# A change to a kernel

A Trainium2 kernel in Tile for eight cores. Each change is traced through the code before it is run; then its result is given, and at the end why.

## The inputs

From the reference program:

~~~python
kernel_name = 'mk_prb_d1_jaxref_r2_63489b'
~~~

The reference program's inputs, by name, type and shape, before any split over the cores:

~~~text
L0_attn_x: bfloat16 [8, 1024, 512]
L0_attn_W_in: bfloat16 [512, 2048]
L0_attn_conv_w: bfloat16 [1024, 1, 4]
L0_attn_conv_b: bfloat16 [1024]
L0_attn_W_x: bfloat16 [1024, 33]
L0_attn_A_log: bfloat16 [1024, 16]
L0_attn_D_param: bfloat16 [1024]
L0_attn_dt_bias: bfloat16 [1024]
L0_attn_W_out: bfloat16 [1024, 512]
L0_ffn_w_gate: bfloat16 [1408, 512]
L0_ffn_w_up: bfloat16 [1408, 512]
L0_ffn_w_down: bfloat16 [512, 1408]
~~~

## The kernel

This version passes the check below.

~~~python
import numpy as np
import concourse.bass as bass
from concourse import mybir
from concourse.libnrt import (
    PhysicalAddress,
    get_dma_mask_from_physical,
    logical_to_physical_core_id,
)
dt = mybir.dt
BF, F32, I32, U16 = dt.bfloat16, dt.float32, dt.int32, dt.uint16
AF = mybir.ActivationFunctionType
ALU = mybir.AluOpType
AX = mybir.AxisListType
GROUPS = [list(range(8))]
CORES = ("core_a", "core_b", "hbm")
MAGIC = 1.5 * 2.0**22
TIE = 1.0 - 2.0**-21
def input_shard_spec():
    return {
        "L0_attn_x": (CORES, None, None),
        "L0_ffn_w_gate": (CORES, None),
        "L0_ffn_w_up": (CORES, None),
        "L0_ffn_w_down": (CORES, None),
    }
def kernel(tc, ins, outs):
    nc = tc.nc
    out = outs[0]
    T, DM, DI, NS, NI = 1024, 512, 1024, 16, 1408
    KD = DI // 128
    KM = DM // 128
    TT = T // 128
    CH = 512
    CHUNKS = [(0, 512), (512, 256), (768, 256)]
    SG = 4
    JB = 88
    x_d = ins["L0_attn_x"]
    cD = nc.dram_tensor("c_rows", [NS, T], BF)
    zD = nc.dram_tensor("z_rows", [128, KD, T], BF)
    xcD = nc.dram_tensor("xc_rows", [128, KD, T], BF)
    ident_d = nc.inline_tensor(np.eye(128, dtype=np.float32), name="ident_f32")
    v, act, pool_e, pe, sp = nc.vector, nc.scalar, nc.gpsimd, nc.tensor, nc.sync
    with (
        tc.sbuf_pool(name="const", bufs=1) as cp,
        tc.psum_pool(name="ps", bufs=1) as pp,
    ):
        def bank(tag, dtype=F32, shape=None):
            bufs = {"g": 3, "bu": 3, "y": 2}[tag]
            if shape is None:
                shape = [128, 512] if dtype == F32 else [128, 1024]
            return pp.tile(shape, dtype, tag=tag, bufs=bufs, name="ps_" + tag)
        rot = [0]
        def anybank(dtype=F32, shape=None):
            rot[0] += 1
            return bank(["bu", "y", "bu", "y", "bu"][rot[0] % 5], dtype, shape)
        ident = cp.tile([128, 128], BF, name="ident")
        pool_e.dma_start(out=ident[:], in_=ident_d[:])
        alog = cp.tile([128, KD * NS], BF, name="alog")
        Aneg = cp.tile([128, KD * NS], F32, name="Aneg")
        cb_b = cp.tile([128, KD], BF, name="cb_b")
        cbias = cp.tile([128, KD], F32, name="cbias")
        dp_b = cp.tile([128, KD], BF, name="dp_b")
        db_b = cp.tile([128, KD], BF, name="db_b")
        dbias = cp.tile([128, KD], F32, name="dbias")
        cw_b = cp.tile([128, KD, 4], BF, name="cw_b")
        wx = cp.tile([128, KD, 33], BF, name="wx")
        diagD = cp.tile([128, KD, 128], BF, name="diagD")
        state = cp.tile([128, KD * NS], F32, name="state")
        xqT = cp.tile([128, KM, T], BF, name="xqT")
        dtt = cp.tile([128, KD, T], BF, name="dtt")
        uT = cp.tile([128, TT, DI], BF, name="uT")
        uTv = uT[:].rearrange("p t (k q) -> p t k q", k=KD)
        Bt = cp.tile([128, TT, NS], F32, name="Bt")
        mine = cp.tile([128, 2112], BF, name="mine")
        def make_diag_b(c0, n, g):
            d = cp.tile([128, CH // 128, SG, 128], BF, name="dB", bufs=NS // SG)
            for t in range(n // 128):
                for s in range(SG):
                    scal = Bt[:, c0 // 128 + t, g * SG + s : g * SG + s + 1]
                    if c0 == 0:
                        v.tensor_scalar(d[:, t, s, :], ident[:], scal, None, ALU.mult)
                    else:
                        act.activation(d[:, t, s, :], ident[:], AF.Copy, scale=scal)
            return d
        def load_c(c0, n, g):
            b = cp.tile([128, SG, CH], BF, name="cB", bufs=NS // SG)
            sp.dma_start(out=b[:, :, 0:n], in_=cD[g * SG : g * SG + SG, c0 : c0 + n].partition_broadcast(128))
            return b
        with tc.sbuf_pool(name="front", bufs=1) as fp:
            xin = fp.tile([128, TT, DM], BF, name="xin")
            for h in range(2):
                sp.dma_start(
                    out=xin[:, 4 * h : 4 * h + 4, :],
                    in_=x_d[0, 512 * h : 512 * h + 512, :].rearrange("(a p) f -> p a f", p=128),
                )
            win_d = ins["L0_attn_W_in"].rearrange("(k p) n -> p k n", p=128)
            winx = fp.tile([128, KM, DI], BF, name="win")
            act.dma_start(out=winx[:], in_=win_d[:, :, 0:DI])
            sp.dma_start(out=cw_b[:], in_=ins["L0_attn_conv_w"].rearrange("(p k) o c -> p k (o c)", k=KD))
            sp.dma_start(out=cb_b[:], in_=ins["L0_attn_conv_b"].rearrange("(p k) -> p k", k=KD))
            sp.dma_start(out=db_b[:], in_=ins["L0_attn_dt_bias"].rearrange("(p k) -> p k", k=KD))
            sp.dma_start(out=dp_b[:], in_=ins["L0_attn_D_param"].rearrange("(p k) -> p k", k=KD))
            sp.dma_start(out=wx[:], in_=ins["L0_attn_W_x"].rearrange("(p k) s -> p k s", k=KD))
            wgu = fp.tile([88, 4, DM], BF, name="wgu")
            sp.dma_start(out=wgu[:, 0:2, :], in_=ins["L0_ffn_w_gate"].rearrange("(e p) f -> p e f", p=88))
            sp.dma_start(out=wgu[:, 2:4, :], in_=ins["L0_ffn_w_up"].rearrange("(e p) f -> p e f", p=88))
            wd = fp.tile([64, NI], BF, name="wd")
            sp.dma_start(out=wd[:], in_=ins["L0_ffn_w_down"][:, :])
            sp.dma_start(out=alog[:], in_=ins["L0_attn_A_log"].rearrange("(p k) s -> p (k s)", k=KD))
            xnT = fp.tile([128, KM, T], BF, name="xnT")
            stats = fp.tile([128, TT, 6], F32, name="stats")
            mv = fp.tile([128, TT, 2], F32, name="mv")
            rstd = fp.tile([128, TT], F32, name="rstd")
            nmr = fp.tile([128, TT], F32, name="nmr")
            xq_scale = fp.tile([128, TT, 32], F32, name="xq_scale")
            xq_rinv = fp.tile([128, TT, 32], F32, name="xq_rinv")
            eps = fp.tile([128, 1], F32, name="eps")
            v.memset(eps[:], 1e-5)
            for h in range(2):
                hs = slice(4 * h, 4 * h + 4)
                for t in range(4 * h, 4 * h + 4):
                    v.bn_stats(stats[:, t, :], xin[:, t, :])
                    v.bn_aggr(mv[:, t, :], stats[:, t, :])
                act.activation(rstd[:, hs], mv[:, hs, 1], AF.Sqrt, bias=eps[:])
                v.reciprocal(rstd[:, hs], rstd[:, hs])
                v.scalar_tensor_tensor(nmr[:, hs], mv[:, hs, 0], -1.0, rstd[:, hs], ALU.mult, ALU.mult)
                for t in range(4 * h, 4 * h + 4):
                    xnb = fp.tile([128, DM], BF, name="xnb", bufs=2)
                    act.activation(xnb[:], xin[:, t, :], AF.Identity, scale=rstd[:, t : t + 1], bias=nmr[:, t : t + 1])
                    tp = bank("g", BF, [128, KM, 128])
                    for k in range(KM):
                        pe.transpose(tp[:, k, :], xnb[:, 128 * k : 128 * k + 128], ident[:])
                    v.tensor_copy(xnT[:, :, 128 * t : 128 * t + 128], tp[:])
            v.tensor_copy(cbias[:], cb_b[:])
            v.tensor_copy(dbias[:], db_b[:])
            wxr = fp.tile([128, KD, 128], BF, name="wxr")
            v.tensor_copy(wxr[:], wx[:, :, 32:33].to_broadcast([128, KD, 128]))
            xc = fp.tile([128, KD, T], BF, name="xc")
            wxv = winx[:].rearrange("p m (q k) -> p m k q", k=KD)
            for k in range(KD):
                cwd = fp.tile([128, 4, 128], BF, name="cwd", bufs=2)
                pool_e.tensor_tensor(
                    cwd[:],
                    ident[:].unsqueeze(1).to_broadcast([128, 4, 128]),
                    cw_b[:, k].unsqueeze(2).to_broadcast([128, 4, 128]),
                    ALU.mult,
                )
                xbp = fp.tile([128, T + 4], BF, name="xbp", bufs=3)
                v.memset(xbp[:, 0:4], 0.0)
                for c in range(2):
                    ps = anybank()
                    for m in range(KM):
                        pe.matmul(ps[:], wxv[:, m, k, :], xnT[:, m, 512 * c : 512 * c + 512], start=(m == 0), stop=(m == KM - 1))
                    (act.copy if c else v.tensor_copy)(xbp[:, 4 + c * 512 : 516 + c * 512], ps[:])
                    ps2 = anybank()
                    for j in range(4):
                        pe.matmul(ps2[:], cwd[:, j, :], xbp[:, 1 + j + c * 512 : 513 + j + c * 512], start=(j == 0), stop=(j == 3))
                    act.activation(xc[:, k, 512 * c : 512 * c + 512], ps2[:], AF.Silu, bias=cbias[:, k : k + 1])
            def quant32(src, dst, nb, P, e_eng, tg, nbuf):
                s3 = src.rearrange("p (b j) -> p b j", j=16)
                t3 = lambda a: a.rearrange("p (b j) -> p b j", j=16)
                scale = fp.tile([128, 32], F32, name=tg + "q_s", bufs=2)[0:P, 0:nb]
                rinv = fp.tile([128, 32], F32, name=tg + "q_r", bufs=2)[0:P, 0:nb]
                va = fp.tile([128, 512], F32, name=tg + "q_v", bufs=nbuf)[0:P, 0 : nb * 16]
                ma = fp.tile([128, 512], F32, name=tg + "q_m", bufs=nbuf)[0:P, 0 : nb * 16]
                v.tensor_reduce(scale, s3, axis=AX.X, op=ALU.max, apply_absolute_value=True)
                v.tensor_scalar(scale, scale, 1.0 / 6.0, 1e-12, ALU.mult, ALU.max)
                v.reciprocal(rinv, scale)
                v.tensor_scalar(rinv, rinv, TIE, None, ALU.mult)
                e_eng.tensor_tensor(t3(va), s3, rinv.unsqueeze(2).to_broadcast([P, nb, 16]), ALU.mult)
                v.tensor_scalar(ma.bitcast(I32), va.bitcast(I32), 0x7F800000, None, ALU.bitwise_and)
                v.tensor_scalar(ma, ma, 1.0, MAGIC, ALU.max, ALU.mult)
                e_eng.tensor_tensor(va, va, ma, ALU.add)
                e_eng.tensor_tensor(va, va, ma, ALU.subtract)
                e_eng.tensor_tensor(dst, t3(va), scale.unsqueeze(2).to_broadcast([P, nb, 16]), ALU.mult)
            mgu = mine[:, 0:1408].rearrange("p (k m j b) -> p k m j b", k=KM, m=2, j=16)
            for m in range(2):
                wq = []
                for e in range(2):
                    wgq = fp.tile([88, DM], BF, name="wgq", bufs=2)
                    quant32(wgu[:, 2 * m + e, :], wgq[:].rearrange("p (b j) -> p b j", j=16), 32, 88, v, "w", 1)
                    wq.append(wgq)
                tp = bank("g", BF, [128, KM, 2, 88])
                for k in range(KM):
                    for e in range(2):
                        pe.transpose(tp[:, k, e, :], wq[e][:, 128 * k : 128 * k + 128], ident[0:88, 0:88])
                for k in range(KM):
                    v.tensor_copy(
                        mgu[:, k, m].rearrange("p j b -> p b j"),
                        tp[:, k].rearrange("p e q -> p (e q)").rearrange("p (b j) -> p b j", j=16),
                    )
            wdq = fp.tile([64, 16, JB], BF, name="wdq")
            for b0 in range(0, JB, 32):
                nb = min(32, JB - b0)
                quant32(wd[:, 16 * b0 : 16 * (b0 + nb)], wdq[:, :, b0 : b0 + nb].rearrange("p j b -> p b j"), nb, 64, v, "w", 1)
            wdqf = wdq[:].rearrange("p j b -> p (j b)")
            tp = bank("g", BF, [128, 11, 64])
            for q in range(11):
                pe.transpose(tp[:, q, :], wdqf[:, 128 * q : 128 * q + 128], ident[0:64, 0:64])
            v.tensor_copy(mine[:, 1408:2112].rearrange("p (q n) -> p q n", n=64), tp[:])
            for t in range(TT):
                xnf = fp.tile([128, DM], F32, name="xnf", bufs=2)
                act.activation(xnf[:], xin[:, t, :], AF.Identity, scale=rstd[:, t : t + 1], bias=nmr[:, t : t + 1])
                xq = fp.tile([128, DM], BF, name="xq", bufs=2)
                quant32(xnf[:], xq[:].rearrange("p (b j) -> p b j", j=16), 32, 128, pool_e, "x", 2)
                tp = bank("g", BF, [128, KM, 128])
                for k in range(KM):
                    pe.transpose(tp[:, k, :], xq[:, 128 * k : 128 * k + 128], ident[:])
                act.copy(xqT[:, :, 128 * t : 128 * t + 128], tp[:])
            for c in range(2):
                cs = slice(c * 512, c * 512 + 512)
                ps = anybank()
                for k in range(KD):
                    pe.matmul(ps[:], wxr[:, k, :], xc[:, k, cs], start=(k == 0), stop=(k == KD - 1))
                for k in range(KD):
                    act.activation(dtt[:, k, cs], ps[:], AF.Softplus, bias=dbias[:, k : k + 1])
                for t in range(c * 4, c * 4 + 4):
                    psb = anybank()
                    for k in range(KD):
                        pe.matmul(psb[:, 0:NS], xc[:, k, 128 * t : 128 * t + 128], wx[:, k, 0:NS], start=(k == 0), stop=(k == KD - 1))
                    v.tensor_copy(Bt[:, t, :], psb[:, 0:NS])
                psc = anybank()
                for k in range(KD):
                    pe.matmul(psc[0:NS, :], wx[:, k, NS : 2 * NS], xc[:, k, cs], start=(k == 0), stop=(k == KD - 1))
                crow = fp.tile([NS, 512], BF, name="crow", bufs=2)
                v.tensor_copy(crow[:], psc[0:NS, :])
                sp.dma_start(out=cD[:, cs], in_=crow[:])
                for k in range(KD):
                    u = fp.tile([128, 512], BF, name="u", bufs=2)
                    v.tensor_tensor(u[:], dtt[:, k, cs], xc[:, k, cs], ALU.mult)
                    tp = anybank(BF, [128, 4, 128])
                    for t in range(4):
                        pe.transpose(tp[:, t, :], u[:, 128 * t : 128 * t + 128], ident[:])
                    (act.copy if k % 2 else v.tensor_copy)(uTv[:, c * 4 : c * 4 + 4, k, :], tp[:])
                if c == 0:
                    act.activation(Aneg[:], alog[:], AF.Exp)
                    v.tensor_scalar(Aneg[:], Aneg[:], -1.0, None, ALU.mult)
                    dB0 = [make_diag_b(0, CHUNKS[0][1], g) for g in range(NS // SG)]
            sp.dma_start(out=xcD[:, :, :], in_=xc[:])
            pool_e.tensor_tensor(
                diagD[:],
                ident[:].unsqueeze(1).to_broadcast([128, KD, 128]),
                dp_b[:].unsqueeze(2).to_broadcast([128, KD, 128]),
                ALU.mult,
            )
            winz = fp.tile([128, KM, DI], BF, name="win")
            sp.dma_start(out=winz[:], in_=win_d[:, :, DI:])
            wzv = winz[:].rearrange("p m (q k) -> p m k q", k=KD)
            for c in range(2):
                cs = slice(c * 512, c * 512 + 512)
                for h in range(2):
                    zt = fp.tile([128, 4, 512], BF, name="zraw", bufs=1)
                    for k in range(4 * h, 4 * h + 4):
                        ps = bank("y")
                        for m in range(KM):
                            pe.matmul(ps[:], wzv[:, m, k, :], xnT[:, m, cs], start=(m == 0), stop=(m == KM - 1))
                        act.copy(zt[:, k - 4 * h, :], ps[:])
                    act.activation(zt[:], zt[:], AF.Silu)
                    sp.dma_start(out=zD[:, 4 * h : 4 * h + 4, cs], in_=zt[:])
        with tc.sbuf_pool(name="main", bufs=1, reuse_waits="tile") as mp:
            every = mp.tile([128, 8, 2112], BF, name="every", tag="big")
            wout = mp.tile([128, KD, DM], BF, name="wout")
            sp.dma_start(out=wout[:], in_=ins["L0_attn_W_out"].rearrange("(p k) n -> p k n", k=KD))
            with tc.collective(replica_groups=GROUPS, shared_outs=[every[:]], sems=1) as cc:
                cc.remote_dma_broadcast_einops(every[:], mine[:], remote_sem=cc.sems[0], repeat="R p f -> S p R f")
                cc.wait_inc(cc.sems[0], 16, acquire=[every[:]])
            ev_gu = every[:, :, 0:1408].rearrange("p r (k m j b) -> p k m j r b", k=KM, m=2, j=16)
            ev_d = every[:, :, 1408:2112].rearrange("p r (q n) -> p q r n", n=64)
            ffnx = mp.tile([128, TT, DM], F32, name="ffnx")
            def ffn_a(t):
                ts_ = slice(128 * t, 128 * t + 128)
                hg = mp.tile([128, NI], BF, name="hg", bufs=1)
                hu = mp.tile([128, NI], BF, name="hu", bufs=1)
                for jg in range(4):
                    for m, dst in ((0, hg), (1, hu)):
                        ps = bank("g")
                        for k in range(KM):
                            pe.matmul(ps[:, 0:352], xqT[:, k, ts_], ev_gu[:, k, m, 4 * jg : 4 * jg + 4], start=(k == 0), stop=(k == KM - 1))
                        act.copy(dst[:, 352 * jg : 352 * jg + 352], ps[:, 0:352])
                act.activation(hg[:], hg[:], AF.Silu)
                hb = mp.tile([128, NI], BF, name="hb", bufs=1)
                v.tensor_tensor(hb[:], hg[:], hu[:], ALU.mult)
                return hb
            def ffn_b(t, hb):
                m1 = mp.tile([128, 704], BF, name="m1", bufs=1)
                m2 = mp.tile([128, 352], BF, name="m2", bufs=1)
                ha = mp.tile([128, NI], BF, name="hm", bufs=1)
                v.tensor_scalar(ha[:].bitcast(U16), hb[:].bitcast(U16), 0x7FFF, None, ALU.bitwise_and)
                v.tensor_tensor(m1[:], ha[:, 0:704], ha[:, 704:], ALU.max)
                v.tensor_tensor(m2[:], m1[:, 0:352], m1[:, 352:], ALU.max)
                v.tensor_tensor(m1[:, 0:176], m2[:, 0:176], m2[:, 176:], ALU.max)
                v.tensor_tensor(m2[:, 0:88], m1[:, 0:88], m1[:, 88:176], ALU.max)
                sc = mp.tile([128, 2, JB], F32, name="sc", bufs=2)
                scb = mp.tile([128, 2, JB], BF, name="scb", bufs=2)
                v.tensor_scalar(sc[:, 0], m2[:, 0:88], 1.0 / 6.0, 1e-12, ALU.mult, ALU.max)
                v.reciprocal(sc[:, 1], sc[:, 0])
                v.tensor_copy(scb[:], sc[:])
                j3 = lambda a: a.rearrange("p (j b) -> p j b", b=JB)
                hv = mp.tile([128, NI], BF, name="hv", bufs=1)
                hm = mp.tile([128, NI], BF, name="hm", bufs=1)
                v.tensor_tensor(j3(hv[:]), j3(hb[:]), scb[:, 1].unsqueeze(1).to_broadcast([128, 16, JB]), ALU.mult)
                v.tensor_scalar(hm[:].bitcast(U16), hv[:].bitcast(U16), 0x7F80, None, ALU.bitwise_and)
                v.tensor_scalar(hm[:], hm[:], 1.0, 96.0, ALU.max, ALU.mult)
                pool_e.tensor_tensor(hv[:], hv[:], hm[:], ALU.add)
                pool_e.tensor_tensor(hv[:], hv[:], hm[:], ALU.subtract)
                v.tensor_tensor(j3(hv[:]), j3(hv[:]), scb[:, 0].unsqueeze(1).to_broadcast([128, 16, JB]), ALU.mult)
                hT = mp.tile([128, 11, 128], BF, name="hT", bufs=1)
                for q0, q1 in ((0, 6), (6, 11)):
                    tp = bank("g", BF, [128, 6, 128])
                    for q in range(q0, q1):
                        pe.transpose(tp[:, q - q0, :], hv[:, 128 * q : 128 * q + 128], ident[:])
                    act.copy(hT[:, q0:q1, :], tp[:, 0 : q1 - q0, :])
                xr = mp.tile([128, DM], BF, name="xr", bufs=2)
                sp.dma_start(out=xr[:], in_=x_d[0, 128 * t : 128 * t + 128, :])
                po = bank("g")
                for q in range(11):
                    pe.matmul(po[:], hT[:, q, :], ev_d[:, q], start=(q == 0), stop=False)
                pe.matmul(po[:], ident[:], xr[:], start=False, stop=True)
                act.copy(ffnx[:, t, :], po[:])
            hbs = {}
            for ci, (c0, n) in enumerate(CHUNKS):
                cs = slice(c0, c0 + n)
                nt, T0 = n // 128, c0 // 128
                last = ci == len(CHUNKS) - 1
                dB = dB0 if ci == 0 else [make_diag_b(c0, n, g) for g in range(NS // SG)]
                cB = [load_c(c0, n, g) for g in range(NS // SG)]
                yg = mp.tile([128, KD, CH], BF, name="yg", bufs=1)
                for k in range(KD):
                    zt = cp.tile([128, CH], BF, name="ztl", bufs=2)
                    sp.dma_start(out=zt[:, 0:n], in_=zD[:, k, cs])
                    xt = cp.tile([128, CH], BF, name="xtl", bufs=2)
                    sp.dma_start(out=xt[:, 0:n], in_=xcD[:, k, cs])
                    yp = bank("y")
                    pe.matmul(yp[:, 0:n], diagD[:, k, :], xt[:, 0:n], start=True, stop=False)
                    for g in range(NS // SG):
                        hh = cp.tile([128, SG, CH], BF, name="hh", bufs=4)
                        for si in range(SG):
                            s = g * SG + si
                            col = k * NS + s
                            dA = cp.tile([128, CH], BF, name="dA", bufs=6)
                            act.activation(dA[:, 0:n], dtt[:, k, cs], AF.Exp, scale=Aneg[:, col : col + 1])
                            bu = bank("bu")
                            for t in range(nt):
                                pe.matmul(bu[:, 128 * t : 128 * t + 128], uTv[:, T0 + t, k, :], dB[g][:, t, si, :], start=True, stop=True)
                            v.tensor_tensor_scan(
                                hh[:, si, 0:n], dA[:, 0:n], bu[:, 0:n],
                                0.0 if ci == 0 else state[:, col : col + 1], ALU.mult, ALU.add,
                            )
                        if not last:
                            act.copy(state[:, k * NS + g * SG : k * NS + g * SG + SG], hh[:, :, n - 1])
                        pool_e.tensor_tensor(hh[:, :, 0:n], hh[:, :, 0:n], cB[g][:, :, 0:n], ALU.mult)
                        for si in range(SG):
                            pe.matmul(yp[:, 0:n], ident[:], hh[:, si, 0:n], start=False, stop=(g == NS // SG - 1 and si == SG - 1))
                    v.tensor_tensor(yg[:, k, 0:n], yp[:, 0:n], zt[:, 0:n], ALU.mult)
                    if ci == 0:
                        ffn_b(k, ffn_a(k))
                ob = mp.tile([128, CH // 128, DM], BF, name="ob", bufs=1)
                for t in range(nt):
                    po = bank("g")
                    for k in range(KD):
                        pe.matmul(po[:], yg[:, k, 128 * t : 128 * t + 128], wout[:, k, :], start=(k == 0), stop=(k == KD - 1))
                    v.tensor_tensor(ob[:, t, :], po[:], ffnx[:, T0 + t, :], ALU.add)
                gath = mp.tile([128, 8, CH // 128, DM], BF, name="gath", tag="big")
                with tc.collective(replica_groups=GROUPS, shared_outs=[gath[:]], sems=1, stream=f"out{ci}") as cc:
                    for arm in tc.SwitchCoreId([mybir.EngineType.Pool], n=128):
                        r = arm.logical % 8
                        root = logical_to_physical_core_id(arm.logical - r, arm.node_id_4)
                        rpa = PhysicalAddress.from_phys(root, node_id=arm.node_id_4)
                        if r:
                            cc.remote_dma(
                                gath[:, r, 0:nt], ob[:, 0:nt], remote_sem=cc.sems[0], pid=rpa.pnc, routing_id=rpa.rid,
                                dma_engine_mask=get_dma_mask_from_physical(int(arm) % 128, root),
                            )
                        else:
                            cc.wait_entry_barrier(synchronizes=[gath[:]])
                            m = 0
                            for q in range(1, 8):
                                qp = logical_to_physical_core_id(arm.logical + q, arm.node_id_4)
                                m += bin(get_dma_mask_from_physical(qp, root)).count("1")
                            cc.wait_inc(cc.sems[0], m, acquire=[gath[:]])
                pid = nc.sync.partition_id()
                o_v = out[:, cs, :].rearrange("r (t p) f -> r p t f", p=128)
                sp.dma_start(out=o_v[0], in_=ob[:, 0:nt])
                for r in range(1, 8):
                    sp.dma_start(out=o_v[r], in_=gath[:, r, 0:nt], cond=(pid < 1))
~~~

## The check

Each version is built for the chip and then run in the instruction-level simulator with its race detector on. The run must end, and the outputs must be finite and agree with the reference within bounds. A version can fail by a data race, a semaphore race, a deadlock, NaN or inf, wrong values, a read of memory that it has not written, or a refusal by the build. The simulator fills memory that was never written with NaN and refuses most reads of bytes that still belong to an earlier tile. Tile gives a tile its slot at its first write; tiles of one tag take their slots in the order in which the code first writes them, while other ready work may be reordered; a deadlock over slots is found when the kernel is built. The race detector takes semaphore waits and drains, with what follows from them, as order. Queue order serves between TensorE's matmuls and transposes, except in the row-tile case below; on another engine it does not order a compute instruction's write after an earlier compute instruction's read, whatever the distance. It also counts as data races, when nothing orders them, two engines on one PSUM bank and 32-partition quadrant, reads included; two matmuls from different row tiles of one tiling mode into one bank and quadrant; and two Pool instructions in which different Q7 cores both read or both write the same 16 partitions, the cores being counted from each operand's start partition. A wait on an engine's compute instruction covers its earlier compute instructions. Most reads of SBUF or PSUM bytes last written under another tensor's name are refused, padding included.

## Change 1, to the kernel above

~~~diff
--- before.py
+++ after.py
@@ -1,3 +1,4 @@
+import bisect
 import numpy as np
 import concourse.bass as bass
 from concourse import mybir
@@ -206,56 +207,59 @@
                 for k in range(KM):
                     pe.transpose(tp[:, k, :], xq[:, 128 * k : 128 * k + 128], ident[:])
                 act.copy(xqT[:, :, 128 * t : 128 * t + 128], tp[:])
+            ps_dt = []
             for c in range(2):
                 cs = slice(c * 512, c * 512 + 512)
-                ps = anybank()
+                ps = bank("y")
+                ps_dt.append(ps)
                 for k in range(KD):
                     pe.matmul(ps[:], wxr[:, k, :], xc[:, k, cs], start=(k == 0), stop=(k == KD - 1))
-                for k in range(KD):
-                    act.activation(dtt[:, k, cs], ps[:], AF.Softplus, bias=dbias[:, k : k + 1])
-                for t in range(c * 4, c * 4 + 4):
-                    psb = anybank()
+                psb = bank("bu")
+                for t in range(4):
                     for k in range(KD):
-                        pe.matmul(psb[:, 0:NS], xc[:, k, 128 * t : 128 * t + 128], wx[:, k, 0:NS], start=(k == 0), stop=(k == KD - 1))
-                    v.tensor_copy(Bt[:, t, :], psb[:, 0:NS])
-                psc = anybank()
+                        pe.matmul(psb[:, NS * t : NS * t + NS], xc[:, k, 512 * c + 128 * t : 512 * c + 128 * t + 128], wx[:, k, 0:NS], start=(k == 0), stop=(k == KD - 1))
+                v.tensor_copy(Bt[:, 4 * c : 4 * c + 4, :], psb[:, 0 : 4 * NS].rearrange("p (t s) -> p t s", s=NS))
+                psc = bank("bu")
                 for k in range(KD):
                     pe.matmul(psc[0:NS, :], wx[:, k, NS : 2 * NS], xc[:, k, cs], start=(k == 0), stop=(k == KD - 1))
                 crow = fp.tile([NS, 512], BF, name="crow", bufs=2)
                 v.tensor_copy(crow[:], psc[0:NS, :])
                 sp.dma_start(out=cD[:, cs], in_=crow[:])
+                if c == 0:
+                    dB0 = [make_diag_b(0, CHUNKS[0][1], g) for g in range(NS // SG)]
+            sp.dma_start(out=xcD[:, :, :], in_=xc[:])
+            winz = fp.tile([128, KM, DI], BF, name="win")
+            sp.dma_start(out=winz[:], in_=win_d[:, :, DI:])
+            wzv = winz[:].rearrange("p m (q k) -> p m k q", k=KD)
+            for c in range(2):
+                cs = slice(c * 512, c * 512 + 512)
+                for h in range(2):
+                    zt = fp.tile([128, 4, 512], BF, name="zs", bufs=2)
+                    for k in range(4 * h, 4 * h + 4):
+                        ps = bank("bu")
+                        for m in range(KM):
+                            pe.matmul(ps[:], wzv[:, m, k, :], xnT[:, m, cs], start=(m == 0), stop=(m == KM - 1))
+                        act.activation(zt[:, k - 4 * h, :], ps[:], AF.Silu)
+                    sp.dma_start(out=zD[:, 4 * h : 4 * h + 4, cs], in_=zt[:])
+            for c in range(2):
+                cs = slice(c * 512, c * 512 + 512)
+                for k in range(KD):
+                    act.activation(dtt[:, k, cs], ps_dt[c][:], AF.Softplus, bias=dbias[:, k : k + 1])
                 for k in range(KD):
                     u = fp.tile([128, 512], BF, name="u", bufs=2)
                     v.tensor_tensor(u[:], dtt[:, k, cs], xc[:, k, cs], ALU.mult)
-                    tp = anybank(BF, [128, 4, 128])
+                    tp = bank("bu", BF, [128, 4, 128])
                     for t in range(4):
                         pe.transpose(tp[:, t, :], u[:, 128 * t : 128 * t + 128], ident[:])
-                    (act.copy if k % 2 else v.tensor_copy)(uTv[:, c * 4 : c * 4 + 4, k, :], tp[:])
-                if c == 0:
-                    act.activation(Aneg[:], alog[:], AF.Exp)
-                    v.tensor_scalar(Aneg[:], Aneg[:], -1.0, None, ALU.mult)
-                    dB0 = [make_diag_b(0, CHUNKS[0][1], g) for g in range(NS // SG)]
-            sp.dma_start(out=xcD[:, :, :], in_=xc[:])
+                    v.tensor_copy(uTv[:, c * 4 : c * 4 + 4, k, :], tp[:])
+            act.activation(Aneg[:], alog[:], AF.Exp)
+            v.tensor_scalar(Aneg[:], Aneg[:], -1.0, None, ALU.mult)
             pool_e.tensor_tensor(
                 diagD[:],
                 ident[:].unsqueeze(1).to_broadcast([128, KD, 128]),
                 dp_b[:].unsqueeze(2).to_broadcast([128, KD, 128]),
                 ALU.mult,
             )
-            winz = fp.tile([128, KM, DI], BF, name="win")
-            sp.dma_start(out=winz[:], in_=win_d[:, :, DI:])
-            wzv = winz[:].rearrange("p m (q k) -> p m k q", k=KD)
-            for c in range(2):
-                cs = slice(c * 512, c * 512 + 512)
-                for h in range(2):
-                    zt = fp.tile([128, 4, 512], BF, name="zraw", bufs=1)
-                    for k in range(4 * h, 4 * h + 4):
-                        ps = bank("y")
-                        for m in range(KM):
-                            pe.matmul(ps[:], wzv[:, m, k, :], xnT[:, m, cs], start=(m == 0), stop=(m == KM - 1))
-                        act.copy(zt[:, k - 4 * h, :], ps[:])
-                    act.activation(zt[:], zt[:], AF.Silu)
-                    sp.dma_start(out=zD[:, 4 * h : 4 * h + 4, cs], in_=zt[:])
         with tc.sbuf_pool(name="main", bufs=1, reuse_waits="tile") as mp:
             every = mp.tile([128, 8, 2112], BF, name="every", tag="big")
             wout = mp.tile([128, KD, DM], BF, name="wout")
@@ -266,99 +270,170 @@
             ev_gu = every[:, :, 0:1408].rearrange("p r (k m j b) -> p k m j r b", k=KM, m=2, j=16)
             ev_d = every[:, :, 1408:2112].rearrange("p r (q n) -> p q r n", n=64)
             ffnx = mp.tile([128, TT, DM], F32, name="ffnx")
-            def ffn_a(t):
-                ts_ = slice(128 * t, 128 * t + 128)
-                hg = mp.tile([128, NI], BF, name="hg", bufs=1)
-                hu = mp.tile([128, NI], BF, name="hu", bufs=1)
-                for jg in range(4):
-                    for m, dst in ((0, hg), (1, hu)):
-                        ps = bank("g")
-                        for k in range(KM):
-                            pe.matmul(ps[:, 0:352], xqT[:, k, ts_], ev_gu[:, k, m, 4 * jg : 4 * jg + 4], start=(k == 0), stop=(k == KM - 1))
-                        act.copy(dst[:, 352 * jg : 352 * jg + 352], ps[:, 0:352])
-                act.activation(hg[:], hg[:], AF.Silu)
-                hb = mp.tile([128, NI], BF, name="hb", bufs=1)
-                v.tensor_tensor(hb[:], hg[:], hu[:], ALU.mult)
-                return hb
-            def ffn_b(t, hb):
-                m1 = mp.tile([128, 704], BF, name="m1", bufs=1)
+            NG = NS // SG
+            slots = [(ci, k, g, si) for ci in range(len(CHUNKS)) for k in range(KD) for g in range(NG) for si in range(SG)]
+            PER = KD * NS
+            SLOT_US = {512: 1.5, 256: 0.62, 128: 0.34}
+            stime = [0.0]
+            for ci, _, _, _ in slots:
+                stime.append(stime[-1] + SLOT_US[CHUNKS[ci][1]])
+            events = {}
+            def at(slot, fn):
+                events.setdefault(max(slot, 0), []).append(fn)
+            def at_us(t, fn):
+                at(min(bisect.bisect_left(stime, t), len(slots) + 40), fn)
+            dBs = {(0, g): dB0[g] for g in range(NG)}
+            cBs, dAs, bus, hhs, yps, xts, zts, ygs, obs = {}, {}, {}, {}, {}, {}, {}, {}, {}
+            ffn_t = {}
+            def ctx(ci):
+                c0, n = CHUNKS[ci]
+                return c0, n, slice(c0, c0 + n), n // 128, c0 // 128
+            def do_exp(j):
+                ci, k, g, si = slots[j]
+                c0, n, cs, nt, T0 = ctx(ci)
+                col = k * NS + g * SG + si
+                dA = cp.tile([128, CH], BF, name="dA", bufs=8)
+                act.activation(dA[:, 0:n], dtt[:, k, cs], AF.Exp, scale=Aneg[:, col : col + 1])
+                dAs[j] = dA
+            def do_bu(j):
+                ci, k, g, si = slots[j]
+                c0, n, cs, nt, T0 = ctx(ci)
+                bu = bank("bu")
+                for t in range(nt):
+                    pe.matmul(bu[:, 128 * t : 128 * t + 128], uTv[:, T0 + t, k, :], dBs[ci, g][:, t, si, :], start=True, stop=True)
+                bus[j] = bu
+            def do_scan(j):
+                ci, k, g, si = slots[j]
+                c0, n, cs, nt, T0 = ctx(ci)
+                col = k * NS + g * SG + si
+                if si == 0:
+                    hhs[j // SG] = cp.tile([128, SG, CH], BF, name="hh", bufs=4)
+                v.tensor_tensor_scan(
+                    hhs[j // SG][:, si, 0:n], dAs.pop(j)[:, 0:n], bus.pop(j)[:, 0:n],
+                    0.0 if ci == 0 else state[:, col : col + 1], ALU.mult, ALU.add,
+                )
+            def do_hc(G):
+                ci, k, g, _ = slots[G * SG]
+                c0, n, cs, nt, T0 = ctx(ci)
+                hh = hhs[G]
+                if ci + 1 < len(CHUNKS):
+                    pool_e.tensor_copy(state[:, k * NS + g * SG : k * NS + g * SG + SG], hh[:, :, n - 1])
+                final = G >= len(slots) // SG - 2
+                (v if final else pool_e).tensor_tensor(hh[:, :, 0:n], hh[:, :, 0:n], cBs[ci, g][:, :, 0:n], ALU.mult)
+            def do_yacc(G, si):
+                ci, k, g, _ = slots[G * SG]
+                c0, n, cs, nt, T0 = ctx(ci)
+                if g == 0 and si == 0:
+                    yps[ci, k] = bank("y")
+                    pe.matmul(yps[ci, k][:, 0:n], diagD[:, k, :], xts.pop((ci, k))[:, 0:n], start=True, stop=False)
+                pe.matmul(yps[ci, k][:, 0:n], ident[:], hhs[G][:, si, 0:n], start=False, stop=(g == NG - 1 and si == SG - 1))
+                if si == SG - 1:
+                    hhs.pop(G)
+            def do_yg(ci, k):
+                c0, n, cs, nt, T0 = ctx(ci)
+                if k == 0:
+                    ygs[ci] = mp.tile([128, KD, CH], BF, name="yg", bufs=1)
+                v.tensor_tensor(ygs[ci][:, k, 0:n], yps.pop((ci, k))[:, 0:n], zts.pop((ci, k))[:, 0:n], ALU.mult)
+            def do_loads(ci, k):
+                c0, n, cs, nt, T0 = ctx(ci)
+                zts[ci, k] = cp.tile([128, CH], BF, name="ztl", bufs=2)
+                sp.dma_start(out=zts[ci, k][:, 0:n], in_=zD[:, k, cs])
+                xts[ci, k] = cp.tile([128, CH], BF, name="xtl", bufs=2)
+                sp.dma_start(out=xts[ci, k][:, 0:n], in_=xcD[:, k, cs])
+            def ffn_mm(t, u):
+                jg, m = u // 2, u % 2
+                if u == 0:
+                    ffn_t[t] = {
+                        "h0": mp.tile([128, NI], BF, name="hg", bufs=2),
+                        "h1": mp.tile([128, NI], BF, name="hu", bufs=2),
+                    }
+                ps = bank("g")
+                for k in range(KM):
+                    pe.matmul(ps[:, 0:352], xqT[:, k, 128 * t : 128 * t + 128], ev_gu[:, k, m, 4 * jg : 4 * jg + 4], start=(k == 0), stop=(k == KM - 1))
+                ffn_t[t]["ps", u] = ps
+            def ffn_ev(t, u):
+                jg, m = u // 2, u % 2
+                act.copy(ffn_t[t][f"h{m}"][:, 352 * jg : 352 * jg + 352], ffn_t[t].pop(("ps", u))[:, 0:352])
+            def ffn_silu(t):
+                act.activation(ffn_t[t]["h0"][:], ffn_t[t]["h0"][:], AF.Silu)
+            def ffn_q1(t):
+                d = ffn_t[t]
+                hb = d["hb"] = mp.tile([128, NI], BF, name="hb", bufs=1)
+                v.tensor_tensor(hb[:], d["h0"][:], d["h1"][:], ALU.mult)
+            def ffn_q2(t):
+                d = ffn_t[t]
+                ha = d["ha"] = mp.tile([128, NI], BF, name="hm", bufs=1)
+                m1 = d["m1"] = mp.tile([128, 704], BF, name="m1", bufs=1)
+                v.tensor_scalar(ha[:].bitcast(U16), d["hb"][:].bitcast(U16), 0x7FFF, None, ALU.bitwise_and)
+                v.tensor_tensor(m1[:], ha[:, 0:704], ha[:, 704:], ALU.max)
+            def ffn_q3(t):
+                d = ffn_t[t]
+                m1 = d["m1"]
                 m2 = mp.tile([128, 352], BF, name="m2", bufs=1)
-                ha = mp.tile([128, NI], BF, name="hm", bufs=1)
-                v.tensor_scalar(ha[:].bitcast(U16), hb[:].bitcast(U16), 0x7FFF, None, ALU.bitwise_and)
-                v.tensor_tensor(m1[:], ha[:, 0:704], ha[:, 704:], ALU.max)
                 v.tensor_tensor(m2[:], m1[:, 0:352], m1[:, 352:], ALU.max)
                 v.tensor_tensor(m1[:, 0:176], m2[:, 0:176], m2[:, 176:], ALU.max)
                 v.tensor_tensor(m2[:, 0:88], m1[:, 0:88], m1[:, 88:176], ALU.max)
-                sc = mp.tile([128, 2, JB], F32, name="sc", bufs=2)
-                scb = mp.tile([128, 2, JB], BF, name="scb", bufs=2)
+                sc = d["sc"] = mp.tile([128, 2, JB], F32, name="sc", bufs=1)
                 v.tensor_scalar(sc[:, 0], m2[:, 0:88], 1.0 / 6.0, 1e-12, ALU.mult, ALU.max)
-                v.reciprocal(sc[:, 1], sc[:, 0])
-                v.tensor_copy(scb[:], sc[:])
-                j3 = lambda a: a.rearrange("p (j b) -> p j b", b=JB)
-                hv = mp.tile([128, NI], BF, name="hv", bufs=1)
-                hm = mp.tile([128, NI], BF, name="hm", bufs=1)
-                v.tensor_tensor(j3(hv[:]), j3(hb[:]), scb[:, 1].unsqueeze(1).to_broadcast([128, 16, JB]), ALU.mult)
-                v.tensor_scalar(hm[:].bitcast(U16), hv[:].bitcast(U16), 0x7F80, None, ALU.bitwise_and)
+            def ffn_q4(t):
+                d = ffn_t[t]
+                scb = d["scb"] = mp.tile([128, 2, JB], BF, name="scb", bufs=2)
+                v.reciprocal(d["sc"][:, 1], d["sc"][:, 0])
+                v.tensor_copy(scb[:], d["sc"][:])
+            j3 = lambda a: a.rearrange("p (j b) -> p j b", b=JB)
+            def ffn_q5(t):
+                d = ffn_t[t]
+                hv = d["hv"] = mp.tile([128, NI], BF, name="hv", bufs=2)
+                v.tensor_tensor(j3(hv[:]), j3(d["hb"][:]), d["scb"][:, 1].unsqueeze(1).to_broadcast([128, 16, JB]), ALU.mult)
+            def ffn_q6(t):
+                d = ffn_t[t]
+                hm = d["hm"] = mp.tile([128, NI], BF, name="hm", bufs=1)
+                v.tensor_scalar(hm[:].bitcast(U16), d["hv"][:].bitcast(U16), 0x7F80, None, ALU.bitwise_and)
                 v.tensor_scalar(hm[:], hm[:], 1.0, 96.0, ALU.max, ALU.mult)
-                pool_e.tensor_tensor(hv[:], hv[:], hm[:], ALU.add)
-                pool_e.tensor_tensor(hv[:], hv[:], hm[:], ALU.subtract)
-                v.tensor_tensor(j3(hv[:]), j3(hv[:]), scb[:, 0].unsqueeze(1).to_broadcast([128, 16, JB]), ALU.mult)
-                hT = mp.tile([128, 11, 128], BF, name="hT", bufs=1)
-                for q0, q1 in ((0, 6), (6, 11)):
-                    tp = bank("g", BF, [128, 6, 128])
-                    for q in range(q0, q1):
-                        pe.transpose(tp[:, q - q0, :], hv[:, 128 * q : 128 * q + 128], ident[:])
-                    act.copy(hT[:, q0:q1, :], tp[:, 0 : q1 - q0, :])
-                xr = mp.tile([128, DM], BF, name="xr", bufs=2)
-                sp.dma_start(out=xr[:], in_=x_d[0, 128 * t : 128 * t + 128, :])
-                po = bank("g")
-                for q in range(11):
-                    pe.matmul(po[:], hT[:, q, :], ev_d[:, q], start=(q == 0), stop=False)
-                pe.matmul(po[:], ident[:], xr[:], start=False, stop=True)
-                act.copy(ffnx[:, t, :], po[:])
-            hbs = {}
-            for ci, (c0, n) in enumerate(CHUNKS):
-                cs = slice(c0, c0 + n)
-                nt, T0 = n // 128, c0 // 128
-                last = ci == len(CHUNKS) - 1
-                dB = dB0 if ci == 0 else [make_diag_b(c0, n, g) for g in range(NS // SG)]
-                cB = [load_c(c0, n, g) for g in range(NS // SG)]
-                yg = mp.tile([128, KD, CH], BF, name="yg", bufs=1)
-                for k in range(KD):
-                    zt = cp.tile([128, CH], BF, name="ztl", bufs=2)
-                    sp.dma_start(out=zt[:, 0:n], in_=zD[:, k, cs])
-                    xt = cp.tile([128, CH], BF, name="xtl", bufs=2)
-                    sp.dma_start(out=xt[:, 0:n], in_=xcD[:, k, cs])
-                    yp = bank("y")
-                    pe.matmul(yp[:, 0:n], diagD[:, k, :], xt[:, 0:n], start=True, stop=False)
-                    for g in range(NS // SG):
-                        hh = cp.tile([128, SG, CH], BF, name="hh", bufs=4)
-                        for si in range(SG):
-                            s = g * SG + si
-                            col = k * NS + s
-                            dA = cp.tile([128, CH], BF, name="dA", bufs=6)
-                            act.activation(dA[:, 0:n], dtt[:, k, cs], AF.Exp, scale=Aneg[:, col : col + 1])
-                            bu = bank("bu")
-                            for t in range(nt):
-                                pe.matmul(bu[:, 128 * t : 128 * t + 128], uTv[:, T0 + t, k, :], dB[g][:, t, si, :], start=True, stop=True)
-                            v.tensor_tensor_scan(
-                                hh[:, si, 0:n], dA[:, 0:n], bu[:, 0:n],
-                                0.0 if ci == 0 else state[:, col : col + 1], ALU.mult, ALU.add,
-                            )
-                        if not last:
-                            act.copy(state[:, k * NS + g * SG : k * NS + g * SG + SG], hh[:, :, n - 1])
-                        pool_e.tensor_tensor(hh[:, :, 0:n], hh[:, :, 0:n], cB[g][:, :, 0:n], ALU.mult)
-                        for si in range(SG):
-                            pe.matmul(yp[:, 0:n], ident[:], hh[:, si, 0:n], start=False, stop=(g == NS // SG - 1 and si == SG - 1))
-                    v.tensor_tensor(yg[:, k, 0:n], yp[:, 0:n], zt[:, 0:n], ALU.mult)
-                    if ci == 0:
-                        ffn_b(k, ffn_a(k))
-                ob = mp.tile([128, CH // 128, DM], BF, name="ob", bufs=1)
-                for t in range(nt):
-                    po = bank("g")
-                    for k in range(KD):
-                        pe.matmul(po[:], yg[:, k, 128 * t : 128 * t + 128], wout[:, k, :], start=(k == 0), stop=(k == KD - 1))
-                    v.tensor_tensor(ob[:, t, :], po[:], ffnx[:, T0 + t, :], ALU.add)
+            def ffn_q7(t, op):
+                d = ffn_t[t]
+                pool_e.tensor_tensor(d["hv"][:], d["hv"][:], d["hm"][:], op)
+            def ffn_q8(t):
+                d = ffn_t[t]
+                v.tensor_tensor(j3(d["hv"][:]), j3(d["hv"][:]), d["scb"][:, 0].unsqueeze(1).to_broadcast([128, 16, JB]), ALU.mult)
+            def ffn_tr(t, h):
+                d = ffn_t[t]
+                if h == 0:
+                    d["hT"] = mp.tile([128, 11, 128], BF, name="hT", bufs=1)
+                    d["xr"] = mp.tile([128, DM], BF, name="xr", bufs=2)
+                    sp.dma_start(out=d["xr"][:], in_=x_d[0, 128 * t : 128 * t + 128, :])
+                q0, q1 = ((0, 6), (6, 11))[h]
+                tp = d["tp", h] = bank("g", BF, [128, 6, 128])
+                for q in range(q0, q1):
+                    pe.transpose(tp[:, q - q0, :], d["hv"][:, 128 * q : 128 * q + 128], ident[:])
+            def ffn_trc(t, h):
+                d = ffn_t[t]
+                q0, q1 = ((0, 6), (6, 11))[h]
+                act.copy(d["hT"][:, q0:q1, :], d.pop(("tp", h))[:, 0 : q1 - q0, :])
+            def ffn_dn(t, i):
+                d = ffn_t[t]
+                if i == 0:
+                    d["po"] = bank("g")
+                for q in range(4 * i, min(4 * i + 4, 11)):
+                    pe.matmul(d["po"][:], d["hT"][:, q, :], ev_d[:, q], start=(q == 0), stop=False)
+                if i == 2:
+                    pe.matmul(d["po"][:], ident[:], d["xr"][:], start=False, stop=True)
+            def ffn_out(t):
+                act.copy(ffnx[:, t, :], ffn_t.pop(t)["po"][:])
+            def wo_mm(ci, t, k0, k1):
+                po = obs.get((ci, t))
+                if po is None:
+                    po = obs[ci, t] = bank("g")
+                for k in range(k0, k1):
+                    pe.matmul(po[:], ygs[ci][:, k, 128 * t : 128 * t + 128], wout[:, k, :], start=(k == 0), stop=(k == KD - 1))
+            def wo_add(ci, t):
+                c0, n, cs, nt, T0 = ctx(ci)
+                if t == 0:
+                    obs[ci] = mp.tile([128, CH // 128, DM], BF, name="ob", bufs=1)
+                v.tensor_tensor(obs[ci][:, t, :], obs.pop((ci, t))[:], ffnx[:, T0 + t, :], ALU.add)
+            def deliver(ci):
+                c0, n, cs, nt, T0 = ctx(ci)
+                ob = obs[ci]
                 gath = mp.tile([128, 8, CH // 128, DM], BF, name="gath", tag="big")
                 with tc.collective(replica_groups=GROUPS, shared_outs=[gath[:]], sems=1, stream=f"out{ci}") as cc:
                     for arm in tc.SwitchCoreId([mybir.EngineType.Pool], n=128):
@@ -382,3 +457,77 @@
                 sp.dma_start(out=o_v[0], in_=ob[:, 0:nt])
                 for r in range(1, 8):
                     sp.dma_start(out=o_v[r], in_=gath[:, r, 0:nt], cond=(pid < 1))
+            NSL = len(slots)
+            LEXP, LBU = 6, 2
+            for j, (ci, k, g, si) in enumerate(slots):
+                G = j // SG
+                if si == 0 and g == 0:
+                    at(j - 10, lambda ci=ci, k=k: do_loads(ci, k))
+                if k == 0 and si == 0:
+                    if ci:
+                        def mk(ci=ci, g=g):
+                            c0, n = CHUNKS[ci]
+                            dBs[ci, g] = make_diag_b(c0, n, g)
+                        at(j - 16 + SG - LBU + 1, mk)
+                    at(j - 16 + 8 if ci else 0, lambda ci=ci, g=g: cBs.__setitem__((ci, g), load_c(CHUNKS[ci][0], CHUNKS[ci][1], g)))
+                if si == SG - 1:
+                    at(j + 1, lambda G=G: do_hc(G))
+                    for i in range(SG):
+                        at(j + SG + 2 + i, lambda G=G, i=i: do_yacc(G, i))
+                    if g == NG - 1:
+                        at(j + 2 * SG + 3, lambda ci=ci, k=k: do_yg(ci, k))
+            t0 = 12.0
+            for t in range(TT):
+                b = t0 + 23.5 * t
+                for u in range(8):
+                    at_us(b + 2.9 * u, lambda t=t, u=u: ffn_mm(t, u))
+                    at_us(b + 2.9 * u + 2.5, lambda t=t, u=u: ffn_ev(t, u))
+                at_us(b + 24.5, lambda t=t: ffn_silu(t))
+                for i, f in enumerate((ffn_q1, ffn_q2, ffn_q3, ffn_q4, ffn_q5, ffn_q6)):
+                    at_us(b + 30 + 1.5 * i, lambda t=t, f=f: f(t))
+                at_us(b + 40, lambda t=t: ffn_q7(t, ALU.add))
+                at_us(b + 46, lambda t=t: ffn_q7(t, ALU.subtract))
+                at_us(b + 54, lambda t=t: ffn_q8(t))
+                for h in range(2):
+                    at_us(b + 57 + 1.5 * h, lambda t=t, h=h: ffn_tr(t, h))
+                    at_us(b + 59 + 1.5 * h, lambda t=t, h=h: ffn_trc(t, h))
+                for i in range(3):
+                    at_us(b + 63 + 1.5 * i, lambda t=t, i=i: ffn_dn(t, i))
+                at_us(b + 69, lambda t=t: ffn_out(t))
+            for ci, (c0, n) in enumerate(CHUNKS):
+                nt = n // 128
+                if ci + 1 < len(CHUNKS):
+                    b = stime[(ci + 1) * PER + 3 * SG + 4]
+                    if ci == 0:
+                        b = max(b, t0 + 23.5 * 6 + 69)
+                    for t in range(nt):
+                        for h in range(2):
+                            at_us(b + 4 * t + 2 * h, lambda ci=ci, t=t, h=h: wo_mm(ci, t, 4 * h, 4 * h + 4))
+                        at_us(b + 4 * t + 5, lambda ci=ci, t=t: wo_add(ci, t))
+                    e = b + 4 * nt + 5
+                    if ci == 0:
+                        e = max(e, t0 + 23.5 * 7 + 73)
+                    at_us(e, lambda ci=ci: deliver(ci))
+                else:
+                    for k in range(KD):
+                        jj = ci * PER + 16 * k + 15 + 2 * SG + 4
+                        for t in range(nt):
+                            at(jj, lambda ci=ci, t=t, k=k: wo_mm(ci, t, k, k + 1))
+                    for t in range(nt):
+                        at(NSL + 40 + t, lambda ci=ci, t=t: wo_add(ci, t))
+                    at(NSL + 50, lambda ci=ci: deliver(ci))
+            ET = mybir.EngineType
+            with tc.manual_schedule(engines={ET.PE, ET.Activation, ET.DVE, ET.Pool}):
+                for j in range(LEXP):
+                    do_exp(j)
+                for j in range(LBU):
+                    do_bu(j)
+                for j in range(max(NSL, max(events) + 1)):
+                    if j + LEXP < NSL:
+                        do_exp(j + LEXP)
+                    if j + LBU < NSL:
+                        do_bu(j + LBU)
+                    if j < NSL:
+                        do_scan(j)
+                    for fn in events.pop(j, ()):
+                        fn()
~~~

### Trace

Step 1, hunks in order.
- Import of `bisect`.
- Front: both softplus sources stay in "y" banks (`ps_dt`). B goes through one "bu" bank per half. z moves before softplus, with tag "zs" bufs=2 and SiLU straight from PSUM. u transposes use "bu". `Aneg` comes later.
- Main helpers: the chunk loop becomes closures keyed by slot. `dA` bufs 6→8, `hg`/`hu`/`hv` 1→2, `sc` 2→1. `yg`, `ob`, `hb`, `hm` and tag "big" stay at 1. The state copy moves to Pool.
- Driver: `events` by slot, issued inside `tc.manual_schedule` for PE, Activation, DVE and Pool.

Step 2, front. Do the two held "y" banks starve anything? Between `ps_dt.append(ps)` and softplus every new tile is `bank("bu")`, and bufs of "y" is 2. In `psb[:, NS * t : NS * t + NS]` four groups share a bank, one after another. A later `start=True` clears written-bits but not data (the Trainium skill's PSUM page), and each group is complete before the next starts, so the four results stand. `Aneg` is written before the first `do_exp`. `dB0` needs `Bt` tiles 0..3, written at c=0. This hunk holds.

Step 3, new operands. `pool_e.tensor_copy(state[...], hh[:, :, n - 1])` is SBUF to SBUF, [128,4], legal for Pool. The in-place multiply after it is a write after a read that Tile tracks. State for chunk 1 is read about 128 slots later. `final` sends the last two groups to DVE, also SBUF only. Nothing here fails.

Step 4, space in bytes.
- Const: small tiles 256+256+512+16+32+16+16+32+64+528+2048+512 = 4288; xqT 8192, dtt 16384, uT 16384, Bt 512, mine 4224, dB 16384, cB 16384, ztl and xtl 4096, hh 16384, dA 8192. Sum 111424.
- Main: big 33792, wout 8192, ffnx 16384, hg+hu 11264, hb 2816, hm 2816, m1 1408, m2 704, sc 704, scb 704, hv 5632, hT 2816, xr 2048, yg 8192, ob 4096. Sum 101568.
- Total 212992, which is exactly 208 KiB. Rounding cb_b, dp_b, db_b and wx up to 32 bytes adds 64. The Trainium skill's SBUF page gives the usable space only as about 208 KiB, so a refusal is possible but not settled.

Step 5, dB and cB rotation. For chunk 1, `mk` runs at j-11 with j = 128+4g, so at 117+4g. The old dB[g] is last read by `do_bu(115+4g)`, issued at iteration 113+4g. The first new use is `do_bu(128+4g)` at 126+4g. `load_c` runs at 120+4g, after the last old `do_hc` at 116+4g. Both rotations are in order.

Step 6, ztl. `do_loads(0,2)` is at slot 22, while `do_yg(0,0)` reads ztl(0,0) at 15+11 = 26. The DMA sits on the sync queue and waits for that read. The read at 26 needs nothing from this later DMA, so it only delays.

Step 7, "g" banks (3). Within a tile t, one gate/up bank, then two transposes at b+57 and b+58.5, then `po` at b+63..69. The tightest point is time 235: out-projection tiles t=2 and t=3 and transpose half 0 of t=7 are live when half 1 (176.5+58.5 = 235.0) is issued. `wo_add(0,2)`, at 222+8+5 = 235, is appended later to the same slot. It is on DVE and needs only matmuls already issued, so the banks alone give no cycle.

Step 8, `yg`, bufs=1. When is the second `yg` first written, and when is the first last read?
Writer: `if k == 0: ygs[ci] = mp.tile(..., name="yg", bufs=1)`, then `v.tensor_tensor(ygs[ci][:, k, 0:n], ...)`. It is registered by `at(j + 2 * SG + 3, ...)`. For ci=1, k=0 the last slot is j = 128+15 = 143, so iteration 143+11 = 154.
Readers of `ygs[0]`: `pe.matmul(po[:], ygs[ci][:, k, ...], wout...)` in `wo_mm`. Start: `b = stime[(ci + 1) * PER + 3 * SG + 4]` = stime[144] = 192 + 16·0.62 = 201.92. Then `b = max(b, t0 + 23.5 * 6 + 69)` = max(201.92, 222) = 222. By `bisect_left`, (222-192)/0.62 = 48.4 gives iteration 177. The last, t=3 and h=1, is at 222+12+2 = 236, that is 71 slots beyond 128, iteration 199.
So the write of yg(1) is issued at iteration 154 and the reads that free yg(0) at 177..199.

Step 9, can the readers get ahead? PE and DVE are both in `manual_schedule`, so each follows the printed order. DVE at iteration 154 issues `do_scan(154)`, then `do_yg(1,0)`, which waits for all reads of yg(0). `do_scan(155)` stands behind it on DVE.
PE at iteration 154 has issued `do_bu(156)`. With three "bu" banks, bu 155, 156 and 157 fill them once scan 154 has freed one. `do_bu(158)`, at iteration 156, needs the bank of bu 155, freed only by scan 155. PE stops there, 21 iterations before the first `wo_mm(0, ...)`.
The cycle is: `do_yg(1,0)` waits for `wo_mm(0,3,4,8)`; that stands behind `do_bu(158)` on PE; that waits for `do_scan(155)`; that stands behind `do_yg(1,0)` on DVE. Without the `max`, the reads would start at 144 but still end at about 167, past 154.

Step 10, a check that a second slot does not exist: `yg` is made only in `do_yg`, with `bufs=1`, and no other tag lends it space. "ob" and "big" come later: deliver(0) at 249.5 follows `ffn_dn(7)` at 242.5, so `gath` replaces `every` in order.

Step 11, weighing. The cycle of step 9 holds on every schedule that keeps the written engine order, and slot deadlocks are found at the build. The space total of step 4 is at the line and might refuse first, but the limit is given only approximately. No earlier value fault or race turned up. Forecast: a deadlock over the single `yg` slot.

Verdict before the run: it deadlocks (chance of passing: 4 in 100).

### Result

The version was refused by the build.

~~~text
ValueError: Not enough space for pool "main" with 99.1875 kb per partition, max_allocated=0 in MemoryType.SB. There was 98.96875 kb per partition left
Pool allocated at kernel.py:295
~~~

## Trying a fix

The message concerns `main`: it asks for 99.1875 kb, which is the 101568 bytes of step 4, and finds 98.96875 kb, or 101344 bytes. It is 224 bytes short. Of the tiles counted there, `scb` can give 352 bytes: `ffn_q8(t)` reads it at b+54, and `ffn_q4(t + 1)` rewrites it at b+58, both on DVE. One buffer therefore suffices, and the deeper `hg`, `hu`, `hv` and `dA` stay.

Behind the refusal stands the cycle of step 9, so it must be mended in the same patch. A second `yg` would cost 8192 bytes. Moving its readers costs none: `do_yg(0, 7)` runs at slot 138, and the out-projection can use slots 139 to 149, before `do_yg(1, 0)` at 154. The "g" banks have room there, since the gate and up work of tile 7 ends at 199.3 and the transposes of tile 6 start at 210. `ffnx` tiles 0 to 3 are complete by time 151.5. `deliver(0)` keeps its late time, because `gath` replaces `every`.

~~~diff
--- before.py
+++ after.py
@@ -378,5 +378,5 @@
             def ffn_q4(t):
                 d = ffn_t[t]
-                scb = d["scb"] = mp.tile([128, 2, JB], BF, name="scb", bufs=2)
+                scb = d["scb"] = mp.tile([128, 2, JB], BF, name="scb", bufs=1)
                 v.reciprocal(d["sc"][:, 1], d["sc"][:, 0])
                 v.tensor_copy(scb[:], d["sc"][:])
@@ -498,12 +498,10 @@
                 nt = n // 128
                 if ci + 1 < len(CHUNKS):
-                    b = stime[(ci + 1) * PER + 3 * SG + 4]
-                    if ci == 0:
-                        b = max(b, t0 + 23.5 * 6 + 69)
+                    s0 = (ci + 1) * PER + 2 * SG + 3
                     for t in range(nt):
                         for h in range(2):
-                            at_us(b + 4 * t + 2 * h, lambda ci=ci, t=t, h=h: wo_mm(ci, t, 4 * h, 4 * h + 4))
-                        at_us(b + 4 * t + 5, lambda ci=ci, t=t: wo_add(ci, t))
-                    e = b + 4 * nt + 5
+                            at(s0 + 3 * t + h, lambda ci=ci, t=t, h=h: wo_mm(ci, t, 4 * h, 4 * h + 4))
+                        at(s0 + 3 * t + 3, lambda ci=ci, t=t: wo_add(ci, t))
+                    e = stime[s0 + 3 * nt + 4]
                     if ci == 0:
                         e = max(e, t0 + 23.5 * 7 + 73)
~~~

`main` falls to 101216 bytes, 128 below what was left. Reads of the first `yg` end at slot 149, before 154, and those of the second at 271, before 282, so one buffer serves. At slot 139 the "g" tag holds the last gate/up bank, `po` of tile 5 and the first out-projection bank, which is exactly three. The remaining risk is a fault that the refusal hid, such as the collective inside `manual_schedule`. A pass is more likely than not. Chance of passing: 69 in 100.

The patched version passed the check.

The run confirms that one patch removes the refusal for space and leaves no deadlock; it was not run on a chip. The `yg` cycle was never run alone, so its part is not proven by a test. The patch cures the fault, and the single `scb` buffer adds no wait across engines: every access to `scb` is on DVE. It gives up the second `scb` buffer, which the kernel had before the change, and the later start of the out-projection in chunks 0 and 1; every buffer that the change deepened stays.

## Why change 1 failed

The deciding rule is that all tiles of "main" have to fit in what "const" leaves, each tag counted with all its buffers. The limit comes from the message; the Trainium skill's SBUF page gives only about 208 KiB usable.

The change raised both sides: `name="dA", bufs=8` adds 2048 bytes to "const", `bufs=2` on `hg`, `hu` and `hv` adds 8448 to "main", and `sc` returns 704. Before it, "main" needed 93824 bytes of 103392, a slack of 9568.

On a chip. The build refuses this version, so no program exists and nothing reaches a chip.

The trace in hindsight. Step 4 reached the right place and step 11 ranked it wrongly. Its own 64 bytes of rounding put the total above 208 KiB, since 212992 plus 64 exceeds 212992, yet it was left as "possible but not settled". Against 208 KiB the message means 111648 bytes taken, 160 more than the 111488 of step 4 with rounding, and the printed code does not explain that difference. The overshoot was visible without it. Step 5 also has a wrong number: `at(j - 16 + SG - LBU + 1, mk)` is j-13, so `mk` runs at 115+4g, not 117+4g. That is still after iteration 113+4g, so its conclusion on the order stands.

Step 11 preferred the `yg` cycle as holding "on every schedule", though it said that the space total might refuse first. The message shows that it was refused first here. The cycle of steps 8 and 9 was not run and stays likely. The patched version lacks it: the reads of the first `yg` are issued at slots 139 to 149, ahead of the write at 154.

To carry over. When a change raises `bufs` in any SBUF pool, add the tiles of all SBUF pools open at the same time, each tag with all its buffers and with 32-byte padding; if the sum already exceeds the stated usable space, rank the build's refusal for space above a slot deadlock.
